# A change to a kernel

A Trainium2 kernel in raw Bass. Each change is traced through the code before it is run; then its result is given, and at the end why.

## The inputs

The reference program's inputs, by name, type and shape:

~~~text
L0_attn_x: float32 [4, 1024, 128]
L0_attn_time_decay: float32 [1, 1, 128]
L0_attn_time_first: float32 [1, 1, 128]
L0_attn_time_mix_k: float32 [1, 1, 128]
L0_attn_time_mix_v: float32 [1, 1, 128]
L0_attn_time_mix_r: float32 [1, 1, 128]
L0_attn_Wk: float32 [128, 128]
L0_attn_Wv: float32 [128, 128]
L0_attn_Wr: float32 [128, 128]
L0_attn_Wo: float32 [128, 128]
L0_ffn_w_gate: int32 [384, 128]
L0_ffn_w_up: int32 [384, 128]
L0_ffn_w_down: int32 [128, 384]
L1_attn_Wq: float32 [128, 128]
L1_attn_bq: float32 [128]
L1_attn_Wk: float32 [128, 128]
L1_attn_bk: float32 [128]
L1_attn_Wv: float32 [128, 128]
L1_attn_bv: float32 [128]
L1_attn_Wo: float32 [128, 128]
L1_attn_bo: float32 [128]
L1_ffn_ln_gamma: float32 [128]
L1_ffn_ln_beta: float32 [128]
L1_ffn_abel_w: float32 [128, 128]
L1_ffn_abel_b: float32 [128]
L1_ffn_moe_gate_w: float32 [128, 8]
L1_ffn_moe_gate_b: float32 [8]
L1_ffn_ew1: float32 [8, 128, 256]
L1_ffn_eb1: float32 [8, 256]
L1_ffn_ew2: float32 [8, 256, 128]
L1_ffn_eb2: float32 [8, 128]
L1_ffn_gens: float32 [3, 128, 128]
L1_ffn_gc_w: float32 [256, 1]
L1_ffn_gc_b: float32 [1]
~~~

## The kernel

This version passes the check below. Parts that the changes do not touch are left out, as marked.

~~~python
from contextlib import ExitStack
import concourse.bass as bass
from concourse import mybir
ALU = mybir.AluOpType
ACT = mybir.ActivationFunctionType
F32 = mybir.dt.float32
F16 = mybir.dt.float16
I32 = mybir.dt.int32
U32 = mybir.dt.uint32
AX = mybir.AxisListType
RMAX = bass.bass_isa.ReduceOp.max
P = 128
TILES = 4
CH = P * TILES
LN_EPS = 1e-5
FLOW_EPS = 1e-6
QSCALE = 1.0 / 127.0
# ... lines 18 to 20 left out
HEADS = 16
HD = P // HEADS
# ... lines 23 to 26 left out
    before = [v for v in range(u) if MM1_BANK[v] == MM1_BANK[u]]
# ... lines 28 to 30 left out
def after(eng, sem, count):
    if isinstance(count, int) and count <= 0:
        return
    eng.wait_ge(sem, count)
# ... lines 35 to 38 left out
class Chain:
    def __init__(self, eng, sem, per_chunk=0):
        self.eng, self.sem, self.per_chunk = eng, sem, per_chunk
        self.base = self.n = 0
    def at(self, chunk):
        self.base, self.n = self.per_chunk * chunk, 0
    def link(self, instruction, wait=None):
        instruction.then_inc(self.sem, 1)
        self.n += 1
        if wait:
            wait(self.eng, self.sem, self.base + self.n)
        else:
            self.eng.wait_ge(self.sem, self.base + self.n)
    def close(self):
        assert self.n == self.per_chunk, (self.n, self.per_chunk)
# ... lines 54 to 64 left out
    def take(self, dims, dt=F32, parts=P):
        n = 1
        for d in dims:
            n *= d
        words = n if dt != F16 else n // 2
        view = self.whole[0:parts, self.used:self.used + words]
        self.used += words
        assert self.used <= self.whole.shape[1], self.used
        if dt != F32:
            view = view.bitcast(dt)
        if len(dims) == 2:
            view = view.rearrange("p (a b) -> p a b", a=dims[0])
        if len(dims) == 3:
            view = view.rearrange("p (a b c) -> p a b c", a=dims[0], b=dims[1])
        return view
def macaron_kernel(nc, ins, out):
# ... lines 81 to 83 left out
    NT = TOK // P
# ... lines 85 to 91 left out
    with ctx:
        ctx.enter_context(nc.allow_non_contiguous_dma(reason="small vectors and permuted rows of weights"))
        def sb(name, shape, dt=F32):
            return ctx.enter_context(nc.sbuf_tensor(name, shape, dt))
        def sem(name):
            return ctx.enter_context(nc.semaphore(name))
        bank = [ctx.enter_context(nc.psum_tensor(f"bank{i}", [P, CH], F32)) for i in range(8)]
# ... lines 99 to 109 left out
        rstd = sb("rstd", [P, NT])
        nbias = sb("nbias", [P, NT])
# ... lines 112 to 140 left out
        ones = sb("ones", [1, P])
# ... lines 142 to 145 left out
        fw = sb("fw", [P, 4, P])
        WoR = sb("WoR", [P, HD, P])
        WvR = sb("WvR", [P, HD, P])
        bvR = sb("bvR", [P, HD])
        fb = sb("fb", [P, 2])
        bo = sb("bo", [1, P])
# ... lines 152 to 158 stand in the diff
        sm.wf = a.take([3, HB * P])
        sm.wa = a.take([4, P])
        sm.ew1 = a.take([NU, P])
        sm.ew2 = a.take([NU, P])
        sm.ab = a.take([P])
# ... lines 164 to 180 left out
        sm.R = a.take([P])
# ... lines 182 to 198 left out
        tm.xv = a.take([CH])
# ... lines 200 to 211 left out
        tm.den = a.take([CH])
        tm.lnd = a.take([CH])
# ... lines 214 to 220 left out
        mo.xn = a.take([CH])
# ... lines 222 to 242 left out
        mo.tg = a.take([CH])
        a = Arena(arena)
        fl = Buffers()
        fl.NRM = a.take([2, CH])
# ... lines 247 to 254 stand in the diff
        fl.Cq = a.take([CH])
        fl.Cks = a.take([CH])
# ... lines 257 to 272 stand in the diff
        fl.kv = a.take([2, CH])
        fl.S = a.take([HD, CH])
        fl.pd = a.take([4, CH])
        S0 = Semaphores()
# ... lines 277 to 323 left out
        LN.rstd = sem("norm_rstd")
# ... lines 325 to 344 left out
        TM.own = sem("mix_own")
        TM.xn = sem("mix_xn")
        TM.d = sem("mix_d")
        TM.xkvr = sem("mix_xkvr")
        TM.kv = sem("mix_kv")
# ... lines 350 to 355 left out
        TM.den = sem("mix_den")
# ... lines 357 to 364 left out
        MO.own = sem("moe_own")
        MO.xhi = sem("moe_xhi")
        MO.xlo = sem("moe_xlo")
        MO.xn = sem("moe_xn")
# ... lines 369 to 390 left out
        FL = Semaphores()
        FL.z = sem("flow_z")
        FL.tr = sem("flow_tr")
        FL.x = sem("flow_x")
        FL.own = sem("flow_own")
        FL.inv = sem("flow_inv")
        FL.xn = sem("flow_xn")
        FL.qk = sem("flow_qk")
        FL.sig = sem("flow_sig")
        FL.nqk = sem("flow_nqk")
# ... lines 401 to 407 stand in the diff
        FL.kv = sem("flow_kv")
        FL.s = sem("flow_s")
        FL.pd = sem("flow_pd")
        FL.out = sem("flow_out")
        N_CONST = 10
        N_MOE = 13
        N_FLOW = 4 + 2 + 1 + 2 * (2 * HD - 1)
        CREDIT = 1
        def wait_apart(eng, sem, count):
            eng.wait_ge(sem, count)
            eng.memset(spare[:, 0:1], 0.0)
        def stages(eng, ffn0, mixing, experts, flow):
# ... lines 420 to 424 left out
            eng.wait_ge(FF.x, NCH + CREDIT)
            mixing(TM, 0, 2)
            eng.wait_ge(TM.x, NCH + CREDIT)
            ffn0(FF, NCH, 3)
            eng.wait_ge(FF.x, 2 * NCH + CREDIT)
# ... lines 430 to 432 left out
            eng.wait_ge(FL.x, NCH + CREDIT)
# ... lines 434 to 440 left out
        def _(sp):
# ... lines 442 to 472 left out
            for dst, src in moe_loads:
                sp.dma_start(dst, src).then_inc(S0.w_moe, 16)
            for k, name in enumerate(("Wq", "Wk", "Wv", "Wo")):
                sp.dma_start(fw[:, k, :], ins[f"L1_attn_{name}"]).then_inc(S0.w_flow, 16)
# ... lines 477 to 494 left out
        def _(pool):
# ... lines 496 to 527 left out
            def norm(number, twice=False):
                def link(instruction):
                    norm_chain.link(instruction)
                pool.wait_ge(LN.var, number)
                for part in (slice(0, TILES), slice(TILES, NT)):
# ... lines 533 to 545 left out
                    pool.memset(pool_spare[:, :], 0.0).then_inc(LN.rstd, 1)
            def ffn0(S, first, number):
                norm(number)
                def step(i, p, lead, mid, lag):
                    if mid:
                        for j in range(HB):
                            u = HB * p + j
                            pool.wait_ge(S.hhi, HB * i + j + 1)
                            pool.tensor_tensor(f0.hlo[:, u, :], f0.h[:, u % 2, :], f0.hhi[:, u, :],
                                               ALU.subtract).then_inc(S.hlo, 1)
                pipeline(pool, first, NCH, step)
            def mixing(S, first, number):
                norm(number)
                pool.wait_ge(S.init, 1)
                def step(i, p, lead, mid, lag):
# ... lines 561 to 565 left out
                    if lead:
                        n = (1 - p) * CH
                        pool.wait_ge(S.xn, i + 2)
                        pool.tensor_tensor(tm.D, tm.XN[:, 1 + n:1 + n + CH], tm.XN[:, n:n + CH],
                                           ALU.subtract).then_inc(S.d, 1)
# ... lines 571 to 578 left out
            def experts(S, first, number):
                norm(number, twice=True)
                def step(i, p, lead, mid, lag):
                    def low(u):
                        pool.wait_ge(S.hhi, NU * i + u + 1)
                        pool.tensor_tensor(mo.hlo[:, u % 8, :], mo.hw[:, u % 4, :], mo.hhi[:, u % 8, :],
                                           ALU.subtract).then_inc(S.hlo, 1)
                    for u in range(NU):
                        if mid:
                            low(u)
                pipeline(pool, first, NCH, step)
            def flow(S, first, number):
                norm(number)
                pool.iota(fl.NRM.rearrange("p a n -> p (a n)"), [[1, 2 * CH]], base=1, channel_multiplier=0,
# ... lines 593 to 608 stand in the diff
        @block.scalar
        def _(act):
            A = act.activation
            def setup():
                act.wait_ge(S0.w_gens, 16)
                A(sm.Gabs, sm.G, ACT.Abs).then_inc(S0.gabs, 1)
                for k in range(3):
                    act.wait_ge(S0.trf, k + 1)
                    A(f0hi[:, k, :], bank[k][:, 0:HB * P], ACT.Copy).then_inc(S0.f0hi, 1)
                act.wait_ge(S0.trw, 1)
                A(waT[:, :, :].rearrange("p a b -> p (a b)"), bank[3][:, :], ACT.Copy).then_inc(S0.act, 1)
                A(wneg[:, :], tvec[:, 0:1], ACT.Exp).then_inc(S0.decay, 1)
                act.wait_ge(S0.gtp, 1)
                A(sm.GT.rearrange("p a b -> p (a b)"), bank[6][:, 0:NROT * P], ACT.Copy).then_inc(S0.gt, 1)
                act.wait_ge(S0.w_moe, 16 * N_MOE)
                A(ew1hi[:, :, :], sm.ew1, ACT.Copy, scale=WS).then_inc(S0.e1hi, 1)
                A(abhi[:, :], sm.ab, ACT.Copy, scale=WS).then_inc(S0.e1hi, 1)
                act.wait_ge(S0.rtp, 1)
                A(sm.rotT.rearrange("p a b -> p (a b)"), bank[7][:, 0:NROT * P], ACT.Copy).then_inc(S0.pair, 1)
                act.wait_ge(S0.mtp, 1)
                A(sm.MT, bank[6][:, 0:P], ACT.Copy).then_inc(S0.mt, 1)
                act.wait_ge(S0.rp, 1)
                A(sm.R, bank[7][:, 0:P], ACT.Copy).then_inc(S0.r, 1)
                act.wait_ge(S0.small, 1)
                for n in range(2):
                    A(sm.eb2T[:, n, :], bank[4][:, 0:E], ACT.Copy).then_inc(S0.eb2T, 1)
                for g in range(NU // TILES):
                    act.wait_ge(S0.ft, g + 1)
                    A(sm.blkT.rearrange("p a b -> p (a b)"), bank[0][:, :], ACT.Copy).then_inc(S0.fT, 1)
                    act.wait_ge(S0.fm, g + 1)
                    A(ew2hi[:, TILES * g:TILES * g + TILES, :].rearrange("p a b -> p (a b)"), bank[1][:, :],
                      ACT.Copy, scale=WS).then_inc(S0.fhi, 1)
                act.wait_ge(S0.fm, NU // TILES + 1)
                A(ebhi[:, :], bank[2][0:2 * E, 0:P], ACT.Copy, scale=WS).then_inc(S0.fhi, 1)
            def normalise(z, zp, c, sem, first, number, scale, bias, tiles=range(TILES)):
                if tiles[0] == 0 and isinstance(c, int) and c < first + 2:
                    act.wait_ge(LN.rstd, 2 * number - (c == first))
                for t in tiles:
                    tile = (c - first) * TILES + t
                    last = A(z[:, zp, t * P:(t + 1) * P], X[:, bass.ds((c - first) * CH + t * P, P)], ACT.Identity,
                             bias=bias[:, bass.ds(tile, 1)], scale=scale[:, bass.ds(tile, 1)])
                if tiles[-1] == TILES - 1:
                    last.then_inc(sem, 1)
            def ffn0(S, first, number):
                def step(i, p, lead, mid, lag):
                    def low(j):
                        act.wait_ge(S.h, HB * i + j + 1)
                        A(f0.hhi[:, HB * p + j, :], f0.h[:, (HB * p + j) % 2, :], ACT.Copy).then_inc(S.hhi, 1)
                    for j in range(HB):
                        if mid:
                            act.wait_ge(S.gu, HB * i + j + 1)
                            A(f0.sg[:, (HB * p + j) % 2, :], bank[1 + (HB * p + j) % 2][:, :], ACT.Silu,
                              scale=QSCALE).then_inc(S.sg, 1)
# ... lines 662 to 665 left out
                        if lag and j == 1:
                            act.wait_ge(S.down_mm, i)
                            A(f0.y, bank[5][:, :], ACT.Copy).then_inc(S.y, 1)
                    if lead:
                        act.wait_ge(S.tr, i + 2)
                        A(f0.xhi[:, 1 - p, :], bank[0][:, :], ACT.Copy).then_inc(S.xhi, 1)
# ... lines 672 to 674 left out
            def mixing(S, first, number):
                def step(i, p, lead, mid, lag):
                    if mid:
                        o = p * CH
                        act.wait_ge(S.args, 3 * i + 1)
                        A(tm.ex[:, 0, :], tm.arg[:, 0, :], ACT.Exp).then_inc(S.ex, 1)
                        act.wait_ge(S.args, 3 * i + 2)
                        A(tm.ex[:, 1, :], tm.arg[:, 1, :], ACT.Exp).then_inc(S.ex, 1)
                        act.wait_ge(S.args, 3 * i + 3)
                        A(tm.ex[:, 3, :], tm.arg[:, 3, :], ACT.Exp).then_inc(S.ex, 1)
                        act.wait_ge(S.arg3, i + 1)
                        A(tm.ex[:, 2, :], tm.arg[:, 2, :], ACT.Exp).then_inc(S.ex, 1)
                    if lead:
# ... lines 688 to 690 left out
                        A(tm.XN[:, n:n + CH], bank[0][:, :], ACT.Copy).then_inc(S.xn, 1)
                    if mid:
                        act.wait_ge(S.kv, 3 * i + 3)
                        A(tm.sr, bank[3 + 3 * p][:, :], ACT.Sigmoid).then_inc(S.sr, 1)
                        act.wait_ge(S.den, i + 1)
                        A(tm.lnd, tm.den, ACT.Ln).then_inc(S.dex, 1)
                        act.wait_ge(S.dex, 2 * i + 1)
                        A(tm.r0, tm.lnd, ACT.Exp, scale=-1.0).then_inc(S.dex, 1)
                pipeline(act, first, NCH, step)
            def experts(S, first, number):
                def step(i, p, lead, mid, lag):
                    def high(c, u):
                        act.wait_ge(S.hw, NU * c + u + 1)
                        after(act, S.mm2, NU * c + u - 7)
                        A(mo.hhi[:, u % 8, :], mo.hw[:, u % 4, :], ACT.Copy).then_inc(S.hhi, 1)
                    for u in range(NU):
                        if mid:
                            act.wait_ge(S.mm1, NU * i + u + 1)
                            after(act, S.hw, NU * i + u - 3)
                            A(mo.hf[:, u % 4, :], bank[MM1_BANK[u]][:, :], ACT.Gelu, scale=1.0 / WS,
                              bias=eb1[:, u:u + 1]).then_inc(S.gelu, 1)
                            if u:
# ... lines 713 to 719 stand in the diff
                        if lag and u == 9:
                            act.wait_ge(S.gate, i)
                            A(mo.tg, bank[6][:, :], ACT.Tanh, scale=0.5, bias=gcbh[:, :]).then_inc(S.tg, 1)
                        if lead and u == 10:
                            act.wait_ge(S.dtop, i + 2)
                            A(mo.th, mo.dtop, ACT.Tanh, scale=0.5).then_inc(S.th, 1)
                        if lead and u == NU - 1:
                            act.wait_ge(S.abel_mm, i + 2)
                            A(mo.ab[:, 1 - p, :], bank[6][:, :], ACT.Gelu, scale=1.0 / WS, bias=abel_b[:, :])\
                                .then_inc(S.abel, 1)
                    if mid:
                        high(i, NU - 1)
# ... lines 732 to 758 stand in the diff
        @block.vector
        def _(dve):
            TS, TT, STT = dve.tensor_scalar, dve.tensor_tensor, dve.scalar_tensor_tensor
            flat = "p a b -> p (a b)"
            def setup():
                chain = Chain(dve, S0.dve)
# ... lines 765 to 770 left out
                dve.tensor_reduce(sm.rowsum, sm.Gabs, AX.X, ALU.add).then_inc(S0.rowsum, 1)
                chain.link(dve.reciprocal(sm.cneg.rearrange(flat), sm.thr.rearrange(flat)))
                chain.link(TS(sm.cneg.rearrange(flat), sm.cneg.rearrange(flat), 0.5, -1.0, ALU.mult, ALU.add))
                for k in range(3):
                    dve.wait_ge(S0.f0hi, k + 1)
                    TT(f0lo[:, k, :], bank[k][:, 0:HB * P], f0hi[:, k, :], ALU.subtract).then_inc(S0.f0lo, 1)
# ... lines 777 to 780 left out
                chain.link(TT(sm.shrink, sm.active, sm.cneg, ALU.mult))
                chain.link(TS(sm.shrink, sm.shrink, 1.0, None, ALU.add))
# ... lines 783 to 790 left out
                for n, k in enumerate(range(TAYLOR - 1, 0, -1)):
                    dve.wait_ge(S0.hp, n + 1)
                    STT(out=sm.rot.rearrange(flat), in0=bank[6][:, 0:NROT * P], scalar=1.0 / k,
                        in1=sm.ident3.rearrange(flat), op0=ALU.mult, op1=ALU.add).then_inc(S0.rot, 1)
# ... lines 795 to 877 left out
            def mixing(S, first, number):
                variances(number)
                own = Chain(dve, S.own, 7)
# ... lines 881 to 940 left out
            def experts(S, first, number):
                variances(number)
                own = Chain(dve, S.own, 12)
                def step(i, p, lead, mid, lag):
                    n = 1 - p
                    for u in range(NU):
                        if lag and u == 4:
                            dve.wait_ge(S.mm2, NU * i)
                            STT(out=mo.dm, in0=bank[5][:, :], scalar=1.0 / WS, in1=mo.ab[:, n, :],
                                op0=ALU.mult, op1=ALU.subtract).then_inc(S.dm, 1)
# ... lines 951 to 956 left out
                        if lead and u == 6:
                            dve.wait_ge(S.xn, i + 2)
                            dve.tensor_copy(mo.xhi[:, n, :], mo.xn).then_inc(S.xhi, 1)
                            dve.wait_ge(S.xhi, i + 2)
                            TT(mo.xlo[:, n, :], mo.xn, mo.xhi[:, n, :], ALU.subtract).then_inc(S.xlo, 1)
                        if lead and u == 7:
                            dve.wait_ge(S.z, i + 2)
                            if isinstance(i, int) and i < first + 1:
                                dve.wait_ge(LN.rstd, 2 * number - (i + 1 == first))
# ... lines 966 to 977 left out
                        if lead and u == 8:
                            own.at(i + 1)
                            dve.wait_ge(S.logits, i + 2)
                            own.link(TT(mo.lgs, bank[7][:, 0:TILES * E].rearrange("p (t e) -> p t e", e=E),
                                        gate_b4[:, :, :], ALU.add), wait_apart)
# ... lines 983 to 985 left out
                            TT(mo.dtop.rearrange("p (t o) -> p t o", o=1), mo.top[:, :, 0:1], mo.top[:, :, 1:2],
                               ALU.subtract).then_inc(S.dtop, 1)
# ... lines 988 to 991 left out
                            for m in range(2):
                                own.link(TT(mo.eq[:, m, :, :], iota8[:, :, :],
                                            mo.topf[:, :, m:m + 1].to_broadcast([P, TILES, E]), ALU.is_equal))
                        if lead and u == 11:
                            dve.wait_ge(S.th, i + 2)
                            own.link(TS(mo.w12[:, 0, :], mo.th, 0.5, 0.5, ALU.mult, ALU.add))
                            own.link(TS(mo.w12[:, 1, :], mo.th, -0.5, 0.5, ALU.mult, ALU.add))
                            for m in range(2):
                                wm = mo.w12[:, m, :].rearrange("p (t o) -> p t o", o=1)
                                own.link(TT(mo.eq[:, m, :, :], mo.eq[:, m, :, :],
                                            wm.to_broadcast([P, TILES, E]), ALU.mult))
                            own.link(TT(mo.wd, mo.eq[:, 0, :, :], mo.eq[:, 1, :, :], ALU.add))
                            own.link(dve.tensor_copy(mo.wp[:, :, 0:E], mo.wd))
                            own.close()
                            TT(mo.wp[:, :, E:2 * E], mo.wd, mo.wp[:, :, 0:E], ALU.subtract).then_inc(S.wpair, 1)
                        if lag and u == 13:
# ... lines 1008 to 1013 left out
                        if lead and u == 13:
                            dve.wait_ge(S.wpT, i + 2)
                            dve.tensor_copy(mo.wT[:, n, :], bank[7][0:2 * E, 0:CH // 2].bitcast(F16))\
                               .then_inc(S.wT, 1)
# ... lines 1018 to 1024 stand in the diff
                for n, sem in enumerate((S.x, S.kv, S.out)):
                    dve.memset(spare[:, 1 + n:2 + n], 0.0).then_inc(sem, CREDIT)
                scan = dve.tensor_tensor_scan
                def running(buffer, values, p, start):
                    return scan(buffer, onecol[:, 0:1].to_broadcast([P, CH]), values,
# ... lines 1030 to 1093 stand in the diff
            setup()
            dve.wait_ge(S0.x_first, 16)
            dve.wait_ge(S0.x_rest, 16 * (NCH - 1))
            with dve.Fori(0, NCH) as c:
                tile_stats(c)
            stages(dve, ffn0, mixing, experts, flow)
        @block.tensor
        def _(pe):
            mm, tr = pe.matmul, pe.transpose
            def three(dst, whi, wlo, xhi, xlo, start=True, stop=True):
                mm(dst, whi, xhi, start=start, stop=False, skip_group_check=True)
                mm(dst, whi, xlo, start=False, stop=False, skip_group_check=True)
                return mm(dst, wlo, xhi, start=False, stop=stop, skip_group_check=True)
            def setup():
# ... lines 1108 to 1141 left out
                mm(bank[6][:, 0:P], sm.rot[:, 1, :], sm.rotT[:, 0, :], start=True, stop=True).then_inc(S0.mtp, 1)
                pe.wait_ge(S0.mt, 1)
                mm(bank[7][:, 0:P], sm.MT, sm.rot[:, 2, :], start=True, stop=True).then_inc(S0.rp, 1)
# ... lines 1145 to 1147 left out
                mm(bank[5][:, E:E + 1], ones[:, :], gcb[:, :], start=True, stop=True).then_inc(S0.small2, 1)
# ... lines 1149 to 1167 left out
            def ffn0(S, first, number):
                def step(i, p, lead, mid, lag):
# ... lines 1170 to 1190 left out
                    if lag:
                        pe.wait_ge(S.y, i)
                        after(pe, S.x, i - 1 + CREDIT)
                        for t in range(TILES):
                            tok = slice(t * P, (t + 1) * P)
# ... lines 1196 to 1198 left out
            def mixing(S, first, number):
                def step(i, p, lead, mid, lag):
                    if mid:
                        for m, x in enumerate((tm.xk, tm.xv, tm.xr)):
                            pe.wait_ge(S.xkvr, 3 * i + m + 1)
                            mm(bank[1 + 3 * p + m][:, :], waT[:, m, :], x, start=True, stop=True)\
                                .then_inc(S.kv, 1)
                    if lag:
                        pe.wait_ge(S.y, i)
                        after(pe, S.x, i - 1 + CREDIT)
                        for t in range(TILES):
                            tok = slice(t * P, (t + 1) * P)
# ... lines 1211 to 1215 left out
            def experts(S, first, number):
                def step(i, p, lead, mid, lag):
                    n = 1 - p
                    def second(c, cp, u):
                        pe.wait_ge(S.hlo, NU * c + u + 1)
                        if u == 0:
                            after(pe, S.dm, c)
                            mm(bank[5][:, :], ebhi[:, :], mo.wT[:, cp, :], start=True, stop=False,
                               skip_group_check=True)
                            mm(bank[5][:, :], eblo[:, :], mo.wT[:, cp, :], start=False, stop=False,
                               skip_group_check=True)
                        three(bank[5][:, :], ew2hi[:, u, :], ew2lo[:, u, :], mo.hhi[:, u % 8, :],
                              mo.hlo[:, u % 8, :], start=False, stop=(u == NU - 1)).then_inc(S.mm2, 1)
                    for u in range(NU):
                        if mid:
                            if u == 0:
                                pe.wait_ge(S.xlo, i + 1)
                            if u % EB == 0:
# ... lines 1234 to 1236 left out
                                after(pe, S.hw, NU * i + EB * (e - 1))
                                mm(bank[3 + e % 2][:, :], sel[:, e, :], mo.wT[:, p, :], start=True, stop=True)\
                                    .then_inc(S.wb, 1)
                            after(pe, S.gelu, NU * i + bank_free(u))
                            three(bank[MM1_BANK[u]][:, :], ew1hi[:, u, :], ew1lo[:, u, :], mo.xhi[:, p, :],
                                  mo.xlo[:, p, :]).then_inc(S.mm1, 1)
                        if lag and u < SKEW - 1:
                            for v in range(NU - SKEW + u, NU - SKEW + u + (2 if u == SKEW - 2 else 1)):
# ... lines 1245 to 1251 stand in the diff
                            pe.wait_ge(S.dm, i)
                            if lead:
                                pe.wait_ge(S.xn, i + 2)
                            mm(bank[6][:, :], gc12w[:, :], mo.ab[:, n, :], start=True, stop=False)
                            mm(bank[6][:, :], gc2w[:, :], mo.dm, start=False, stop=True).then_inc(S.gate, 1)
                        if lead and u == 7:
                            pe.wait_ge(S.xn, i + 2)
                            for t in range(TILES):
                                last = mm(bank[7][:, t * E:(t + 1) * E], mo.xn[:, t * P:(t + 1) * P], gate_w[:, :],
                                          start=True, stop=True)
                            last.then_inc(S.logits, 1)
                        if lag and u == 12:
                            pe.wait_ge(S.r, i)
                            for t in range(TILES):
                                tok = slice(t * P, (t + 1) * P)
                                last = tr(bank[6][:, tok], mo.r[:, tok], ident[:, :])
                            last.then_inc(S.rT, 1)
                        if lead and u == 13:
# ... lines 1270 to 1274 left out
                        if lead and u == NU - 1:
                            if lag:
                                pe.wait_ge(S.x, i)
                            pe.wait_ge(S.xlo, i + 2)
                            three(bank[6][:, :], abhi[:, :], ablo[:, :], mo.xhi[:, n, :], mo.xlo[:, n, :])\
                                .then_inc(S.abel_mm, 1)
# ... lines 1281 to 1331 stand in the diff
_INS = ["L0_attn_x", "L0_attn_time_decay", "L0_attn_time_first", "L0_attn_time_mix_k", "L0_attn_time_mix_v",
        "L0_attn_time_mix_r", "L0_attn_Wk", "L0_attn_Wv", "L0_attn_Wr", "L0_attn_Wo", "L0_ffn_w_gate",
        "L0_ffn_w_up", "L0_ffn_w_down", "L1_attn_Wq", "L1_attn_bq", "L1_attn_Wk", "L1_attn_bk", "L1_attn_Wv",
        "L1_attn_bv", "L1_attn_Wo", "L1_attn_bo", "L1_ffn_ln_gamma", "L1_ffn_ln_beta", "L1_ffn_abel_w",
# ... lines 1336 to 1353 left out
~~~

## The check

Each version is built for the chip and then run in the instruction-level simulator with its race detector on. The run must end, and the outputs must be finite and agree with the reference within bounds. A version can fail by a data race, a semaphore race, a deadlock, NaN or inf, wrong values, a read of memory that it has not written, or a refusal by the build. The simulator fills memory that was never written with NaN and refuses most reads of bytes that still belong to an earlier tile. The race detector takes semaphore waits and drains, with what follows from them, as order. Queue order serves between TensorE's matmuls and transposes, except in the row-tile case below; on another engine it does not order a compute instruction's write after an earlier compute instruction's read, whatever the distance. It also counts as data races, when nothing orders them, two engines on one PSUM bank and 32-partition quadrant, reads included; two matmuls from different row tiles of one tiling mode into one bank and quadrant; and two Pool instructions in which different Q7 cores both read or both write the same 16 partitions, the cores being counted from each operand's start partition. A wait on an engine's compute instruction covers its earlier compute instructions. Most reads of SBUF or PSUM bytes last written under another tensor's name are refused, padding included.

## Change 1, to the kernel above

~~~diff
--- before.py
+++ after.py
@@ -152,7 +152,7 @@
         blockones = sb("blockones", [P, P])
         zcol = sb("zcol", [P, 1])
         onecol = sb("onecol", [P, 1])
-        arena = sb("arena", [P, 27000])
+        arena = sb("arena", [P, 31500])
         a = Arena(arena)
         sm = Buffers()
         sm.wi = a.take([3, HB * P], I32)
@@ -247,8 +247,8 @@
         fl.INV = a.take([2, CH])
         fl.z = a.take([2, CH])
         fl.xn = a.take([2, CH])
-        fl.q = a.take([CH])
-        fl.k = a.take([CH])
+        fl.q = a.take([2, CH])
+        fl.k = a.take([2, CH])
         fl.NQ = a.take([CH])
         fl.NK = a.take([CH])
         fl.Ck = a.take([CH])
@@ -257,16 +257,15 @@
         fl.Cqs = a.take([CH])
         fl.Cc = a.take([CH])
         fl.pr = a.take([2, CH])
-        fl.lnd = a.take([2, CH])
-        fl.r = a.take([2, CH])
-        fl.t = a.take([CH])
-        fl.rd = a.take([2, CH])
-        fl.ks = a.take([CH])
+        fl.lnd = a.take([3, CH])
+        fl.r = a.take([3, CH])
+        fl.t = a.take([3, CH])
+        fl.rd = a.take([3, CH])
+        fl.ks = a.take([2, CH])
         fl.c = a.take([2, CH])
         fl.sa = a.take([CH])
         fl.cs = a.take([CH])
-        fl.rc = a.take([CH])
-        fl.m1 = a.take([CH])
+        fl.csnk = a.take([CH])
         fl.kc = a.take([2, CH])
         fl.qr = a.take([CH])
         fl.qq = a.take([2, CH])
@@ -401,7 +400,14 @@
         FL.pr = sem("flow_pr")
         FL.den = sem("flow_den")
         FL.lnr = sem("flow_lnr")
-        FL.sa_cs = sem("flow_sa_cs")
+        FL.sa = sem("flow_sa")
+        FL.cs = sem("flow_cs")
+        FL.cc = sem("flow_cc")
+        FL.lnc = sem("flow_lnc")
+        FL.rd = sem("flow_rd")
+        FL.qr = sem("flow_qr")
+        FL.qq = sem("flow_qq")
+        FL.csnk = sem("flow_csnk")
         FL.c12 = sem("flow_c12")
         FL.kcqq = sem("flow_kcqq")
         FL.v = sem("flow_v")
@@ -593,16 +599,32 @@
                           allow_small_or_imprecise_dtypes=True).then_inc(S0.nrm, 1)
                 pool.wait_ge(S0.nrm, 1)
                 def step(i, p, lead, mid, lag):
-                    if mid:
-                        pool.wait_ge(S.sig, 2 * i + 2)
-                        pool.tensor_tensor(fl.NK, fl.k, fl.NRM[:, p, :], ALU.mult).then_inc(S.nqk, 1)
-                        pool.tensor_tensor(fl.NQ, fl.q, fl.NRM[:, p, :], ALU.mult).then_inc(S.nqk, 1)
-                    for o in range(HD):
-                        if lag:
+                    def weigh(*turns):
+                        for o in turns if lag else ():
                             pool.wait_ge(S.s, HD * (i - 1) + o + 1)
                             after(pool, S.out, HD * (i - 1) + max(o - 3, 0) + CREDIT)
                             pool.tensor_tensor(fl.pd[:, o % 4, :], fl.S[:, o, :], fl.qq[:, 1 - p, :],
                                                ALU.mult).then_inc(S.pd, 1)
+                    if mid:
+                        pool.wait_ge(S.sig, 2 * i + 2)
+                        after(pool, S.csnk, i)
+                        after(pool, S.kcqq, i)
+                        pool.tensor_tensor(fl.NK, fl.k[:, p, :], fl.NRM[:, p, :], ALU.mult).then_inc(S.nqk, 1)
+                        pool.tensor_tensor(fl.NQ, fl.q[:, p, :], fl.NRM[:, p, :], ALU.mult).then_inc(S.nqk, 1)
+                    weigh(0, 1, 2)
+                    if mid:
+                        pool.wait_ge(S.rd, 2 * i + 1)
+                        pool.tensor_tensor(fl.qr, fl.q[:, p, :], fl.rd[:, 0, :], ALU.mult).then_inc(S.qr, 1)
+                    weigh(3)
+                    if mid:
+                        pool.wait_ge(S.cs, i + 1)
+                        pool.tensor_tensor(fl.csnk, fl.cs, fl.NK, ALU.mult).then_inc(S.csnk, 1)
+                    weigh(4)
+                    if mid:
+                        pool.wait_ge(S.sa, i + 1)
+                        pool.wait_ge(S.qr, i + 1)
+                        pool.tensor_tensor(fl.qq[:, p, :], fl.qr, fl.sa, ALU.mult).then_inc(S.qq, 1)
+                    weigh(5, 6, 7)
                 pipeline(pool, first, NCH, step)
             setup()
             stages(pool, ffn0, mixing, experts, flow)
@@ -713,7 +735,7 @@
                                 high(i, u - 1)
                         if lead and u < TILES:
                             normalise(mo.z2, 1 - p, i + 1, S.z, first, number, rr, nbias2, [u])
-                        if lead and u == 5:
+                        if lead and u == 6:
                             act.wait_ge(S.tr, i + 2)
                             A(mo.xn, bank[6][:, :], ACT.Identity, scale=gamma[:, :], bias=beta[:, :])\
                                 .then_inc(S.xn, 1)
@@ -732,27 +754,32 @@
                 pipeline(act, first, NCH, step)
             def flow(S, first, number):
                 def step(i, p, lead, mid, lag):
-                    if mid:
-                        for n, dst in enumerate((fl.q, fl.k)):
-                            act.wait_ge(S.qk, 2 * i + n + 1)
-                            after(act, S.kcqq, 2 * i)
-                            A(dst, bank[1 + n][:, :], ACT.Sigmoid, bias=fb[:, n:n + 1]).then_inc(S.sig, 1)
-                        for n in range(2):
-                            act.wait_ge(S.den, 4 * i + n + 1)
-                            A(fl.lnd[:, n, :], bank[3 + n][:, :], ACT.Ln).then_inc(S.lnr, 1)
-                        for n in range(2):
-                            act.wait_ge(S.lnr, 4 * i + n + 1)
-                            A(fl.r[:, n, :], fl.lnd[:, n, :], ACT.Exp, scale=-1.0).then_inc(S.lnr, 1)
+                    n = 1 - p
                     if lead:
-                        normalise(fl.z, 1 - p, i + 1, S.z, first, number, rstd, nbias)
+                        normalise(fl.z, n, i + 1, S.z, first, number, rstd, nbias)
                         act.wait_ge(S.tr, i + 2)
-                        after(act, S.v, HD * i)
-                        A(fl.xn[:, 1 - p, :], bank[0][:, :], ACT.Copy).then_inc(S.xn, 1)
+                        A(fl.xn[:, n, :], bank[0][:, :], ACT.Copy).then_inc(S.xn, 1)
+                    if mid:
+                        act.preload_act_table_set("natural_log_exp_and_others")
+                        for m in range(2):
+                            act.wait_ge(S.den, 4 * i + m + 1)
+                            A(fl.lnd[:, m, :], bank[3 + m][:, :], ACT.Ln).then_inc(S.lnr, 1)
+                        for m in range(2):
+                            act.wait_ge(S.lnr, 4 * i + m + 1)
+                            A(fl.r[:, m, :], fl.lnd[:, m, :], ACT.Exp, scale=-1.0).then_inc(S.lnr, 1)
                     if mid:
                         act.wait_ge(S.c12, 2 * i + 1)
-                        A(fl.sa, fl.c[:, 0, :], ACT.Sigmoid, scale=-1.0).then_inc(S.sa_cs, 1)
+                        A(fl.cs, fl.c[:, 1, :], ACT.Exp, scale=-1.0).then_inc(S.cs, 1)
+                        act.wait_ge(S.cc, i + 1)
+                        A(fl.lnd[:, 2, :], fl.Cc, ACT.Ln).then_inc(S.lnc, 1)
+                        act.wait_ge(S.lnc, 2 * i + 1)
+                        A(fl.r[:, 2, :], fl.lnd[:, 2, :], ACT.Exp, scale=-1.0).then_inc(S.lnc, 1)
                         act.wait_ge(S.c12, 2 * i + 2)
-                        A(fl.cs, fl.c[:, 1, :], ACT.Exp, scale=-1.0).then_inc(S.sa_cs, 1)
+                        A(fl.sa, fl.c[:, 0, :], ACT.Sigmoid, scale=-1.0).then_inc(S.sa, 1)
+                    if lead:
+                        for m, dst in enumerate((fl.q, fl.k)):
+                            act.wait_ge(S.qk, 2 * i + m + 3)
+                            A(dst[:, n, :], bank[1 + m][:, :], ACT.Sigmoid, bias=fb[:, m:m + 1]).then_inc(S.sig, 1)
                 pipeline(act, first, NCH, step)
             setup()
             stages(act, ffn0, mixing, experts, flow)
@@ -1018,7 +1045,7 @@
                 pipeline(dve, first, NCH, step)
             def flow(S, first, number):
                 variances(number)
-                own = Chain(dve, S.own, 13)
+                own = Chain(dve, S.own, 8)
                 dve.wait_ge(S0.nrm, 1)
                 dve.reciprocal(fl.INV, fl.NRM).then_inc(S.inv, 1)
                 dve.wait_ge(S.inv, 1)
@@ -1030,64 +1057,65 @@
                                 buffer[:, CH - 1:CH] if p else start, ALU.mult, ALU.add)
                 def step(i, p, lead, mid, lag):
                     n = 1 - p
-                    def turn(o):
-                        g = HD * (i - 1) + o
-                        if o == 0:
-                            dve.wait_ge(S.kcqq, 2 * i)
-                        dve.wait_ge(S.v, g + 1)
-                        STT(out=fl.kv[:, o % 2, :], in0=bank[5 + o % 2][:, :], scalar=bvR[:, o:o + 1],
-                            in1=fl.kc[:, n, :], op0=ALU.add, op1=ALU.mult).then_inc(S.kv, 1)
-                        dve.wait_ge(S.kv, g + 1 + CREDIT)
-                        scan(fl.S[:, o, :], onecol[:, 0:1].to_broadcast([P, CH]), fl.kv[:, o % 2, :],
-                             fl.S[:, o, CH - 1:CH] if n else 0.0, ALU.mult, ALU.add).then_inc(S.s, 1)
+                    def turn(*turns):
+                        for o in turns if lag else ():
+                            g = HD * (i - 1) + o
+                            dve.wait_ge(S.v, g + 1)
+                            STT(out=fl.kv[:, o % 2, :], in0=bank[5 + o % 2][:, :], scalar=bvR[:, o:o + 1],
+                                in1=fl.kc[:, n, :], op0=ALU.add, op1=ALU.mult).then_inc(S.kv, 1)
+                            dve.wait_ge(S.kv, g + 1 + CREDIT)
+                            scan(fl.S[:, o, :], onecol[:, 0:1].to_broadcast([P, CH]), fl.kv[:, o % 2, :],
+                                 fl.S[:, o, CH - 1:CH] if n else 0.0, ALU.mult, ALU.add).then_inc(S.s, 1)
+                    def newton(m):
+                        return STT(out=fl.rd[:, m, :], in0=fl.t[:, m, :], scalar=2.0, in1=fl.r[:, m, :],
+                                   op0=ALU.subtract, op1=ALU.mult)
                     if lag:
-                        turn(0)
-                        turn(1)
+                        dve.wait_ge(S.kcqq, i)
                     if mid:
                         own.at(i)
                         dve.wait_ge(S.sig, 2 * i + 2)
-                        running(fl.Ck, fl.k, p, FLOW_EPS)
-                        own.link(running(fl.Cq, fl.q, p, FLOW_EPS))
-                        STT(out=fl.pr[:, 0, :], in0=fl.q, scalar=FLOW_EPS, in1=fl.Ck, op0=ALU.add,
+                        running(fl.Ck, fl.k[:, p, :], p, FLOW_EPS)
+                        own.link(running(fl.Cq, fl.q[:, p, :], p, FLOW_EPS))
+                        STT(out=fl.pr[:, 0, :], in0=fl.q[:, p, :], scalar=FLOW_EPS, in1=fl.Ck, op0=ALU.add,
                             op1=ALU.mult).then_inc(S.pr, 1)
-                        STT(out=fl.pr[:, 1, :], in0=fl.k, scalar=FLOW_EPS, in1=fl.Cq, op0=ALU.add,
+                        STT(out=fl.pr[:, 1, :], in0=fl.k[:, p, :], scalar=FLOW_EPS, in1=fl.Cq, op0=ALU.add,
                             op1=ALU.mult).then_inc(S.pr, 1)
+                    turn(0, 1, 2)
                     if mid:
                         for m in range(2):
                             dve.wait_ge(S.lnr, 4 * i + 3 + m)
-                            own.link(TT(fl.t, bank[3 + m][:, :], fl.r[:, m, :], ALU.mult))
-                            own.link(STT(out=fl.rd[:, m, :], in0=fl.t, scalar=2.0, in1=fl.r[:, m, :],
-                                         op0=ALU.subtract, op1=ALU.mult))
+                            last = TT(fl.t[:, m, :], bank[3 + m][:, :], fl.r[:, m, :], ALU.mult)
+                        own.link(last)
+                        for m in range(2):
+                            newton(m).then_inc(S.rd, 1)
                         dve.wait_ge(S.nqk, 2 * i + 2)
+                        dve.wait_ge(S.rd, 2 * i + 2)
                         for m, (nx, cum) in enumerate(((fl.NK, fl.Cks), (fl.NQ, fl.Cqs))):
-                            own.link(TT(fl.ks, nx, fl.rd[:, 1 - m, :], ALU.mult))
-                            own.link(running(cum, fl.ks, p, -FLOW_EPS))
+                            own.link(TT(fl.ks[:, m, :], nx, fl.rd[:, 1 - m, :], ALU.mult))
+                            own.link(running(cum, fl.ks[:, m, :], p, -FLOW_EPS))
                         for m, (x, cum) in enumerate(((fl.q, fl.Cks), (fl.k, fl.Cqs))):
-                            STT(out=fl.pr[:, m, :], in0=x, scalar=FLOW_EPS, in1=cum, op0=ALU.add,
+                            STT(out=fl.pr[:, m, :], in0=x[:, p, :], scalar=FLOW_EPS, in1=cum, op0=ALU.add,
                                 op1=ALU.mult).then_inc(S.pr, 1)
-                    if lag:
-                        turn(2)
-                        turn(3)
-                    if mid:
-                        for m in range(2):
+                    turn(3)
+                    if mid:
+                        for m in (1, 0):
                             dve.wait_ge(S.den, 4 * i + 3 + m)
                             TT(fl.c[:, m, :], bank[3 + m][:, :], fl.INV[:, p, :], ALU.mult).then_inc(S.c12, 1)
+                    turn(4)
+                    if mid:
+                        dve.wait_ge(S.cs, i + 1)
+                        running(fl.Cc, fl.cs, p, 0.0).then_inc(S.cc, 1)
+                    turn(5)
+                    if mid:
+                        dve.wait_ge(S.lnc, 2 * i + 2)
+                        dve.wait_ge(S.cc, i + 1)
+                        own.link(TT(fl.t[:, 2, :], fl.Cc, fl.r[:, 2, :], ALU.mult))
+                        own.link(newton(2))
+                        dve.wait_ge(S.csnk, i + 1)
+                        TT(fl.kc[:, p, :], fl.csnk, fl.rd[:, 2, :], ALU.mult).then_inc(S.kcqq, 1)
+                        own.close()
+                    turn(6, 7)
                     if lag:
-                        turn(4)
-                        turn(5)
-                    if mid:
-                        dve.wait_ge(S.sa_cs, 2 * i + 2)
-                        own.link(running(fl.Cc, fl.cs, p, 0.0))
-                        own.link(dve.reciprocal(fl.rc, fl.Cc))
-                        own.link(TT(fl.m1, fl.cs, fl.rc, ALU.mult))
-                        own.link(TT(fl.qr, fl.q, fl.rd[:, 0, :], ALU.mult))
-                        TT(fl.kc[:, p, :], fl.m1, fl.NK, ALU.mult).then_inc(S.kcqq, 1)
-                        STT(out=fl.qq[:, p, :], in0=fl.qr, scalar=-1.0, in1=fl.sa, op0=ALU.mult, op1=ALU.mult)\
-                            .then_inc(S.kcqq, 1)
-                        own.close()
-                    if lag:
-                        turn(6)
-                        turn(7)
                         dve.wait_ge(S.out, HD * i + CREDIT)
                         finish_x(i - 1, first, bank[7][:, :], 1.0, S.x, i + CREDIT)
                 pipeline(dve, first, NCH, step)
@@ -1245,7 +1273,7 @@
                                 second(i - 1, n, v)
                         if mid and u >= SKEW:
                             second(i, p, u - SKEW)
-                        if lead and u == 4:
+                        if lead and u == 5:
                             after(pe, S.abel, i + 1)
                             turn_chunk(mo.z2, n, S.z, i + 2, S.tr, 6)
                         if lag and u == 8:
@@ -1281,51 +1309,51 @@
                 pipeline(pe, first, NCH, step)
             def flow(S, first, number):
                 def step(i, p, lead, mid, lag):
-                    def turned_v(o):
-                        after(pe, S.kv, HD * (i - 1) + max(o - 1, 0) + CREDIT)
-                        mm(bank[5 + o % 2][:, :], WvR[:, o, :], fl.xn[:, 1 - p, :], start=True, stop=True)\
-                            .then_inc(S.v, 1)
-                    def project(o):
-                        pe.wait_ge(S.pd, HD * (i - 1) + o + 1)
-                        if o == 0:
-                            after(pe, S.x, i - 1 + CREDIT)
-                        for t in range(TILES):
-                            tok = slice(t * P, (t + 1) * P)
+                    def turned_v(*turns):
+                        for o in turns if lag else ():
+                            after(pe, S.kv, HD * (i - 1) + max(o - 1, 0) + CREDIT)
+                            mm(bank[5 + o % 2][:, :], WvR[:, o, :], fl.xn[:, 1 - p, :], start=True, stop=True)\
+                                .then_inc(S.v, 1)
+                    def project(*turns):
+                        for o in turns if lag else ():
+                            pe.wait_ge(S.pd, HD * (i - 1) + o + 1)
                             if o == 0:
-                                mm(bank[7][:, tok], ones[:, :], bo[:, :], start=(t == 0), stop=False,
-                                   skip_group_check=True)
-                            last = mm(bank[7][:, tok], fl.pd[:, o % 4, tok], WoR[:, o, :], start=False,
-                                      stop=(o == HD - 1), skip_group_check=True)
-                        last.then_inc(S.out, 1)
-                    def sums(first, count):
+                                after(pe, S.x, i - 1 + CREDIT)
+                            for t in range(TILES):
+                                tok = slice(t * P, (t + 1) * P)
+                                if o == 0:
+                                    mm(bank[7][:, tok], ones[:, :], bo[:, :], start=(t == 0), stop=False,
+                                       skip_group_check=True)
+                                last = mm(bank[7][:, tok], fl.pd[:, o % 4, tok], WoR[:, o, :], start=False,
+                                          stop=(o == HD - 1), skip_group_check=True)
+                            last.then_inc(S.out, 1)
+                    def sums(count):
                         for m in range(2):
                             pe.wait_ge(S.pr, count + m)
                             mm(bank[3 + m][:, :], blockones[:, :], fl.pr[:, m, :], start=True, stop=True)\
                                 .then_inc(S.den, 1)
-                    if lag:
-                        turned_v(0)
-                        turned_v(1)
-                    if mid:
-                        pe.wait_ge(S.xn, i + 1)
-                        after(pe, S.sig, 2 * i)
-                        for m in range(2):
-                            mm(bank[1 + m][:, :], fw[:, m, :], fl.xn[:, p, :], start=True, stop=True)\
-                                .then_inc(S.qk, 1)
-                        sums(0, 4 * i + 1)
-                    if lag:
-                        for o in (2, 3):
-                            turned_v(o)
-                        project(0)
+                    turned_v(0, 1)
+                    if mid:
+                        sums(4 * i + 1)
+                    turned_v(2)
                     if lead:
                         turn_chunk(fl.z, 1 - p, S.z, i + 2, S.tr)
-                    if mid:
-                        sums(1, 4 * i + 3)
-                    if lag:
-                        for o in range(4, HD):
-                            turned_v(o)
-                            project(o - 3)
-                        for o in range(HD - 3, HD):
-                            project(o)
+                    turned_v(3, 4)
+                    project(0)
+                    if lead:
+                        pe.wait_ge(S.xn, i + 2)
+                        for m in range(2):
+                            mm(bank[1 + m][:, :], fw[:, m, :], fl.xn[:, 1 - p, :], start=True, stop=True)\
+                                .then_inc(S.qk, 1)
+                    project(1)
+                    if mid:
+                        sums(4 * i + 3)
+                    turned_v(5)
+                    project(2)
+                    turned_v(6)
+                    project(3)
+                    turned_v(7)
+                    project(4, 5, 6, 7)
                 pipeline(pe, first, NCH, step)
             setup()
             stages(pe, ffn0, mixing, experts, flow)
~~~

### Trace

1. Hunks in order.
 - `arena` grows from 27000 to 31500 words.
 - `fl.q`, `fl.k`, `fl.ks` get two slots. `fl.lnd`, `fl.r`, `fl.t`, `fl.rd` get three. `fl.rc` and `fl.m1` go, and `fl.csnk` comes. `fl.xn` stays `a.take([2, CH])`.
 - `FL.sa_cs` is split into `sa` and `cs`; new are `cc`, `lnc`, `rd`, `qr`, `qq`, `csnk`.
 - Pool flow: NK/NQ read slot p; `qr`, `csnk`, `qq` move to Pool between `weigh` turns.
 - ACT experts: `xn` moves from u == 5 to 6. PE experts: `turn_chunk` moves from u == 4 to 5.
 - ACT flow: lead normalise and `xn` come first, Sigmoid of q/k becomes lead work, and `after(act, S.v, HD * i)` and `after(act, S.kcqq, 2 * i)` go.
 - DVE flow: the chain is 8, the turns are regrouped, and a Newton step replaces the reciprocal of Cc.
 - PE flow: the q/k matmuls move to lead, and the `turned_v` and `project` order is new.

2. Arena. The added slots are q 1, k 1, lnd 1, r 1, t 2, rd 1, ks 1, and rc/m1 to csnk is -1. The net is 7 x 512 = 3584 words, below the 4500 added. The rest of the SBUF total cannot be formed from the printed lines.

3. Does the DVE chain close at 8? Links are Cq (1), the last t (1), ks and running twice (4), t slot 2 (1), newton(2) (1). The sum is 8, so `own.close()` holds.

4. First trips, as a deadlock test. `pipeline` itself is left out; lead, mid and lag stand for chunks i+1, i and i-1, as the counts `S.xn, i + 2` and `HD * (i - 1)` show.
 At i = -1, PE transposes chunk 0 (tr 1), ACT writes xn (1), PE issues qk 1 and 2, and ACT waits `2 * i + m + 3` = 1, 2 and raises sig to 2.
 At i = 0, DVE gets sig 2 and raises pr to 2, and PE gives den 1 and 2. ACT has already served chunk 1's xn after tr 2, then gives lnr 1 to 4. DVE takes lnr 3 and 4 and raises rd to 2. Pool has nqk 2 from sig 2. DVE gives pr 3 and 4, and PE gives den 3 and 4.
 The order `for m in (1, 0)` makes c12 = 1 mean `c[:, 1]`, which is what the Exp into `fl.cs` reads. Then cs 1, cc 1, lnc 1 and 2, csnk 1 and kcqq 1 follow, and sa waits for c12 = 2. No cycle appears.

5. Banks 1 and 2 lost `after(pe, S.sig, 2 * i)`. Can PE overwrite chunk i's logits before ACT reads them? PE waits `S.xn, i + 2`. ACT issues that xn in step i, after the two Sigmoids of chunk i at the end of step i-1, and a wait on a compute instruction covers its engine's earlier compute ones. Closed by `pe.wait_ge(S.xn, i + 2)`.

6. Slots of q and k. ACT writes chunk i+1 into slot n, last read for chunk i-1. ACT has just waited `S.c12, 2 * i + 2`. DVE's c12 of chunk i follows its own reads of chunk i-1 and its wait on `S.csnk`, which Pool issues after `qr` and NQ. Those reads are covered.

7. Banks 3 and 4. `sums(4 * i + 3)` waits for pr 4i+3 and 4i+4, which DVE issues after both t products and after its lnr waits covered ACT's Ln. The next chunk's pr comes after c12. Closed.

8. `fl.xn` lost its guard `after(act, S.v, HD * i)`. That count was all 8 turned matmuls of each chunk through i-1. Who now protects slot n = 1 - p?
 The writer in step i is `A(fl.xn[:, n, :], bank[0][:, :], ACT.Copy).then_inc(S.xn, 1)`, for chunk i+1. The reader in the same step is `mm(bank[5 + o % 2][:, :], WvR[:, o, :], fl.xn[:, 1 - p, :], ...)`, for chunk i-1. Both name the same 512 columns.

9. Trip i = 1, with p = 1 and n = 0. PE issues turned_v(0, 1), sums(5), turned_v(2), then `turn_chunk(fl.z, 1 - p, S.z, i + 2, S.tr)`, raising tr to 3. After it come turned_v(3, 4), project(0) and `pe.wait_ge(S.xn, i + 2)` for 3, then the q/k matmuls, then turned_v(5), turned_v(6) and turned_v(7).
 ACT in this step runs normalise of chunk 2, then `act.wait_ge(S.tr, i + 2)` for 3, and then writes `fl.xn[:, 0, :]` with chunk 2. The tr wait covers turned_v(0) to (2) and nothing later.

10. Does some other path order turned_v(3) and (4) before the ACT copy? Between its Sigmoids of chunk 1 and this copy, ACT has the normalise, whose only wait is on `LN.rstd` and only for early chunks, and the tr wait. Neither carries S.v or S.kv of chunk 0 past turn 2. In the other direction, turned_v(3) waits for `S.kv` at HD * 0 + 2 + 1 = 3, and turned_v(4) for 4. DVE's kv turns do not wait on S.xn of chunk 2. DVE turn 2 stands ahead of the lnr wait, and turn 3 follows lnr values that ACT gives only after the copy has been issued. For turned_v(3), neither direction is ordered. Queue order on PE says nothing about ACT, because the engines run on separate streams and meet only through semaphores (the Trainium skill, the big picture). This is an unordered SBUF read and write.

11. turned_v(5) to (7) follow `pe.wait_ge(S.xn, i + 2)`. They are ordered after the copy, so they multiply chunk 2's normalised tokens in place of chunk 0's. The values for o = 5, 6, 7 of chunk 0 would be wrong even without a race.

12. Does a trip with both lead and lag exist? It needs three chunks. NCH is not printed. The printed `if lead:` with `if lag: pe.wait_ge(S.x, i)` inside, and the removed guard itself, both served such a trip, and `isinstance(c, int)` in `normalise` shows that chunk numbers also run as loop registers. With only two chunks, lead and lag would never meet and neither fault would arise; the code's shape makes that unlikely.

13. Remaining places. `fl.qq` slot p is written by Pool over chunk i-2's value, whose pd reads reach Pool through S.out, DVE's `finish_x` and later chain waits. `fl.csnk` and NK are guarded by `after(pool, S.kcqq, i)`. Pool operands are all SBUF.
 In experts, PE's transpose at u == 5 precedes logits at u == 7, and ACT's xn at u == 6 precedes both users. The hw lines of DVE are left out. The table-preload call is not shown elsewhere; its set name matches one that the Trainium skill lists under ScalarE's activation LUTs.

14. Ranking. The unordered pair of ACT's xn write and PE's turned_v(3) read in slot 0 at i = 1 is met first and holds on any schedule. The stale order of turned_v(5) to (7) would give wrong values afterwards. Nothing earlier in the trips stops the run, so the forecast is that the race detector reports the `fl.xn` slot.

Verdict before the run: it fails with a data race (chance of passing: 4 in 100).

### Result

The version failed with a data race.

~~~text
RaceCondition: Single-core race (core 0)
READ(arena) without proper synchronization with prior op WRITE(arena) which is Pool instruction #295, but this READ is only synchronized with Pool instructions through #294.
Prior Instruction I-687 :  PL TensorTensor wait:S[flow_qr]>=1 out=[dt.float32@arena_set+22016:[[31500, 128], [1, 512]]] in=[dt.float32@arena_set+21504:[[31500, 128], [1, 512]], dt.float32@arena_set+18944:[[31500, 128], [1, 512]]] op=AluOpType.mult  update:S[flow_qq]++1
Current Instruction I-712 :  PL TensorTensor wait:S[flow_out]>=R[Pool_tmp_708] out=[dt.float32@arena_set+28160:[[31500, 128], [1, 512]]] in=[dt.float32@arena_set+24064:[[31500, 128], [1, 512]], dt.float32@arena_set+22016:[[31500, 128], [1, 512]]] op=AluOpType.mult  update:S[flow_pd]++1
~~~

## Trying a fix

I-687 is Pool's product of `fl.qr` and `fl.sa` into `fl.qq`, written at arena offset 22016. I-712 is Pool's `weigh` product, which reads offset 22016 with `fl.S` at 24064. It is synchronized with Pool only through #294, one short of #295. The change moved `qq` from DVE to Pool. DVE's `S.s` used to carry it; now `weigh` waits only for `S.s` and `S.out`, never `S.qq`. A wait for `S.qq` at i before `weigh(0, 1, 2)` supplies that order, and also orders the next `fl.qr` write. Steps 8 to 11 found a second slip: chunk i+1 replaces chunk i-1 in `fl.xn` while `turned_v` needs it. A separate buffer must feed the early q/k matmuls, and `fl.xn` must be filled after `S.v` reaches HD * i.

~~~diff
--- before.py
+++ after.py
@@ -273,4 +273,5 @@
         fl.S = a.take([HD, CH])
         fl.pd = a.take([4, CH])
+        fl.xq = a.take([CH])
         S0 = Semaphores()
         S0.x_first = sem("setup_x_first")
@@ -612,4 +613,6 @@
                         pool.tensor_tensor(fl.NK, fl.k[:, p, :], fl.NRM[:, p, :], ALU.mult).then_inc(S.nqk, 1)
                         pool.tensor_tensor(fl.NQ, fl.q[:, p, :], fl.NRM[:, p, :], ALU.mult).then_inc(S.nqk, 1)
+                    if lag:
+                        pool.wait_ge(S.qq, i)
                     weigh(0, 1, 2)
                     if mid:
@@ -759,5 +762,5 @@
                         normalise(fl.z, n, i + 1, S.z, first, number, rstd, nbias)
                         act.wait_ge(S.tr, i + 2)
-                        A(fl.xn[:, n, :], bank[0][:, :], ACT.Copy).then_inc(S.xn, 1)
+                        A(fl.xq, bank[0][:, :], ACT.Copy).then_inc(S.xn, 1)
                     if mid:
                         act.preload_act_table_set("natural_log_exp_and_others")
@@ -781,4 +784,6 @@
                             act.wait_ge(S.qk, 2 * i + m + 3)
                             A(dst[:, n, :], bank[1 + m][:, :], ACT.Sigmoid, bias=fb[:, m:m + 1]).then_inc(S.sig, 1)
+                        after(act, S.v, HD * i)
+                        A(fl.xn[:, n, :], bank[0][:, :], ACT.Copy)
                 pipeline(act, first, NCH, step)
             setup()
@@ -1344,5 +1349,5 @@
                         pe.wait_ge(S.xn, i + 2)
                         for m in range(2):
-                            mm(bank[1 + m][:, :], fw[:, m, :], fl.xn[:, 1 - p, :], start=True, stop=True)\
+                            mm(bank[1 + m][:, :], fw[:, m, :], fl.xq, start=True, stop=True)\
                                 .then_inc(S.qk, 1)
                     project(1)
~~~

Pool's own `qq` is now waited for. `fl.xn` changes only after all eight turned matmuls of chunk i-1; PE's later waits on `pr` cover the new copy. Bank 0 stays safe likely because `turn_chunk` waits for the next `S.z`. The buffer `pd` ends at 28160 + 2048 = 30208, so `xq` ends at 30720, below 31500. The new ACT wait stands after everything that step's turns need, so no cycle appears. Left-out `pipeline` and `turn_chunk` lines remain the risk. Chance of passing: 82 in 100.

The patched version passed the check.

The run confirms the two repairs together; it does not show that `fl.xn` alone would have failed, and the patched version was not run on a chip. The patch cures the fault, and `fl.xq` keeps the early q/k matmuls. It takes 512 more words, and ACT ends a lead step that also has lag with a wait for `S.v`. "A separate buffer must feed" is too strong: one for the turned matmuls would also serve. The bank 0 argument guessed at `turn_chunk`.

## Why change 1 failed

The rule comes from the check and the message: a Pool read of an earlier Pool write counts as ordered only if a wait or a drain covers that write. In the kernel before the change DVE wrote `qq`, and `dve.wait_ge(S.kcqq, 2 * i)` before turn 0 led through `S.s` to Pool.

The second fault, in `fl.xn`, has the plain rule that a buffer may be refilled only after its last reader, and `after(act, S.v, HD * i)` ahead of the copy kept it.

Chip harm from the `qq` pair is unclear: both operands start at partition 0, so each core reads what it wrote, while the Trainium skill's GPSIMD page states the stale read for a different core's partitions.

The trace in hindsight. The forecast class was reached by a wrong cause: steps 8 to 10 chose `fl.xn`, the message names the `fl.qq` slot.

Step 14 is false in "is met first" and "Nothing earlier in the trips stops the run". Step 13 tested only the overwriting of `qq`, never the next-step read on the same engine, so it missed the fault.

The `fl.xn` fault stands by the printed code if some step has both lead and lag, but no run reported it, and the patched version mends both places at once. Steps 4 and 12 rested on the left-out `pipeline` and NCH. The failing run settles that a step with lag ran.

To carry over. When a producer moves onto the engine of its consumer, check that some wait or drain still covers that very instruction before the read. A semaphore raised by the instruction just ahead of it, as csnk here, does not.
